# A change to a kernel

A Trainium2 kernel in raw Bass. Each change is traced through the code before it is run; then its result is given, and at the end why.

## The inputs

From the reference program:

~~~python
kernel_name = 'mk_seq_postln_d1_jaxref_r8_3d4cdb'
~~~

The reference program's inputs, by name, type and shape:

~~~text
L0_attn_hidden_states: float32 [4, 256, 512]
L0_attn_qkv_w: float32 [12288, 512]
L0_attn_out_w: float32 [512, 4096]
L0_attn_gate_w: float32 [4096, 512]
L0_attn_norm_w: float32 [4096]
L0_ffn_base_W: float32 [512, 512]
L0_ffn_base_b: float32 [512]
L0_ffn_router_W: float32 [15, 512]
L0_ffn_router_b: float32 [15]
L0_ffn_A: float32 [8, 16, 512]
L0_ffn_B: float32 [8, 512, 16]
L0_ffn_expert_map: int32 [15]
~~~

## The kernel

This version passes the check below.

~~~python
import numpy as np
import concourse.bass as bass
from concourse import mybir
from concourse.alu_op_type import AluOpType as ALU
from contextlib import ExitStack
FP32 = mybir.dt.float32
FP32R = mybir.dt.float32r
I32 = mybir.dt.int32
ACT = mybir.ActivationFunctionType
AX = mybir.AxisListType
P = 128
BATCH, SEQ, HID = 4, 256, 512
TOK = BATCH * SEQ
TT = TOK // P
HEADS, BLOCK = 32, 32
KT = HID // P
HG = 4
GROUPS = HEADS // HG
W = 512
SC = SEQ + P
NEXP, NROUTE, RANK = 8, 15, 16
AR = NEXP * RANK + 16
SCALING = 2.0
EPS = 1e-5
CHUNKS = (["q", "k", "v", "v", "v", "v", "g"] + ["q", "k", "o", "o", "o", "o", "g"]
          + ["q", "k", "g"] + ["q", "k", "g"])
NCH = len(CHUNKS)
QCH = [0, 7, 14, 17]
KCH = [1, 8, 15, 18]
GCH = [6, 13, 16, 19]
VCH, OCH = 2, 9
SPLITS = [range(first, gate + 1) for first, gate in zip((VCH, OCH, QCH[2], QCH[3]), GCH)]
AHEAD = 10
RAW = 5
XCH = 2 * KT
TAIL_OCH, BASECH, BCH = 0, 4, 8
CONSTS = 7
NSTREAM = GROUPS * NCH + AHEAD
PROJ = ["q"] * 2 + ["k"] * 2 + ["v"] * TT + ["g"] * 2 + (["q"] * 2 + ["k"] * 2 + ["g"] * 2) * 3
NPROJ = len(PROJ)
NSILU = sum(j != "g" for j in PROJ)
NGATE = NPROJ - NSILU
QJOB, KJOB, GJOB, VJOB = [0, 14, 20, 26], [2, 16, 22, 28], [12, 18, 24, 30], 4
WARMUP = 11
DVE_X = 3
TAIL_BANK = [4, 5, 2, 3, 0, 1, 6, 7]
FFN_BANK = [2, 3, 0, 1, 7, 2, 3, 0]
def silu_no(i):
    return sum(j != "g" for j in PROJ[:i])
def gate_no(i):
    return sum(j == "g" for j in PROJ[:i])
def build(nc, stream, xt, x, decay, norm_w, base_b, lora_router, router_b, expert_map, ident_in, ones_in, fresh_in, out):
    ctx = ExitStack()
    with ctx:
        def sb(name, shape, dt=FP32):
            return ctx.enter_context(nc.sbuf_tensor(name, shape, dt))
        def sem(name):
            return ctx.enter_context(nc.semaphore(name))
        raw = sb("raw", [P, RAW, W])
        wh = sb("wh", [P, AHEAD, W], FP32R)
        wl = sb("wl", [P, AHEAD, W], FP32R)
        xh = sb("xh", [P, KT, TOK], FP32R)
        xl = sb("xl", [P, KT, TOK], FP32R)
        q2 = sb("q2", [P, 2, TOK], FP32R)
        qh, ql = q2[:, 0, :], q2[:, 1, :]
        kh = sb("kh", [P, TOK], FP32R)
        kl = sb("kl", [P, TOK], FP32R)
        vh = sb("vh", [P, TT, W], FP32R)
        vl = sb("vl", [P, TT, W], FP32R)
        s2 = sb("s2", [P, 2, BATCH, SC], FP32R)
        sh, sl = s2[:, 0, :, :], s2[:, 1, :, :]
        yh = sb("yh", [P, HG, TOK], FP32R)
        yl = sb("yl", [P, HG, TOK], FP32R)
        sig = sb("sig", [P, 2, W])
        gate = sb("gate", [P, 2, W])
        sfull = sb("sfull", [P, 2, W])
        sq = sb("sq", [P, 2, W])
        bb = sq[:, 0, :]
        sqacc = sb("sqacc", [P, 2, W])
        acc = sb("acc", [P, TT, HID])
        dec = sb("dec", [P, 2, SEQ])
        nw = sb("nw", [P, HEADS])
        ident = sb("ident", [P, P])
        ones = sb("ones", [P, 2])
        ar = sb("ar", [P, KT, AR])
        arh = sb("arh", [P, KT, AR], FP32R)
        arl = sb("arl", [P, KT, AR], FP32R)
        rb = sb("rb", [P, NROUTE])
        emap = sb("emap", [P, NROUTE], I32)
        fresh = sb("fresh", [P, HG * NROUTE])
        route = sb("route", [P, NEXP, NROUTE])
        rms = sb("rms", [P, TT])
        meansq = sb("meansq", [P, TT])
        warm = sb("warm", [P, TT])
        half_power = sb("half_power", [P, TT])
        stat = sb("stat", [P, 2 * TT, 6])
        mv = sb("mv", [P, 2 * TT, 2])
        var_eps = sb("var_eps", [P, 2 * TT])
        neg_mean = sb("neg_mean", [P, 2 * TT])
        rstd = sb("rstd", [P, 2 * TT])
        shift = sb("shift", [P, 2 * TT])
        prob = sb("prob", [P, HG, NROUTE])
        red = sb("red", [P, HG])
        top = sb("top", [P, HG, NEXP])
        above = sb("above", [P, HG, NROUTE])
        equal = sb("equal", [P, HG, NROUTE])
        taken = sb("taken", [P, HG, NROUTE])
        wexp = sfull[:, :, :].rearrange("p a n -> p (a n)")[:, 0:HG * NEXP * NROUTE]\
            .rearrange("p (t e i) -> p t e i", t=HG, e=NEXP)
        wsum = sb("wsum", [P, HG, NEXP])
        hw = sig[:, 0, :].rearrange("p (t n) -> p t n", t=HG)
        ps = ctx.enter_context(nc.psum_tensor("ps", [P, 8, W], FP32))
        PROJ_B, S_B, AO_B = 0, 4, 6
        x_in = [sem(f"x_in{i}") for i in range(XCH)]
        zeros_set, x_hi, x_lo = sem("zeros_set"), sem("x_hi"), sem("x_lo")
        raw_in = [sem(f"raw_in{i}") for i in range(RAW)]
        bias_in = sem("bias_in")
        dec_in = [sem(f"dec_in{i}") for i in range(2)]
        const_in = sem("const_in")
        stored = [sem(f"stored{t}") for t in range(TT)]
        split_hi, split_lo = sem("split_hi"), sem("split_lo")
        ar_hi, ar_lo = sem("ar_hi"), sem("ar_lo")
        proj_done, sig_done, silu_full = sem("proj_done"), sem("sig_done"), sem("silu_full")
        silu_hi, silu_lo, gate_done = sem("silu_hi"), sem("silu_lo"), sem("gate_done")
        s_parts = sem("s_parts")
        s_done, s_full, s_hi, s_lo = sem("s_done"), sem("s_full"), sem("s_hi"), sem("s_lo")
        att_done, sq_done, sq_added = sem("att_done"), sem("sq_done"), sem("sq_added")
        att_part, att_full = sem("att_part"), sem("att_full")
        y_full, y_hi, y_lo = sem("y_full"), sem("y_hi"), sem("y_lo")
        o_done, o_added = sem("o_done"), sem("o_added")
        ss_done, meansq_done, rms_done, power_set = sem("ss_done"), sem("meansq_done"), sem("rms_done"), sem("power_set")
        acc_scaled, x_added, last_added, x1_done, stats_done = sem("acc_scaled"), sem("x_added"), sem("last_added"), sem("x1_done"), sem("stats_done")
        affine_done, ln1_done, bias_added = sem("affine_done"), sem("ln1_done"), sem("bias_added")
        pool_step = sem("pool_step")
        tr_done, tr_hi, tr_lo = sem("tr_done"), sem("tr_hi"), sem("tr_lo")
        hl_done, shifted, exp_done, hw_done = sem("hl_done"), sem("shifted"), sem("exp_done"), sem("hw_done")
        ht_done, ht_hi, ht_lo = sem("ht_done"), sem("ht_hi"), sem("ht_lo")
        ffn_done, ffn_read, out_ready = sem("ffn_done"), sem("ffn_read"), sem("out_ready")
        ffn_copied, ffn_added = sem("ffn_copied"), sem("ffn_added")
        dve_step = sem("dve_step")
        block = ctx.enter_context(nc.Block())
        def half(i):
            return slice(i * W, i * W + W)
        def tile(t):
            return slice(t * P, t * P + P)
        def att_banks(e, c0, c1):
            return ps[:, S_B + 2 * e:S_B + 2 * e + 2, c0:c1]
        def by_batch(ap):
            return ap.rearrange("p (b n) -> p b n", b=2)
        def f32(ap):
            return ap.bitcast(FP32)
        @block.sync
        def _(sp):
            def load(m):
                sp.dma_start(raw[:, m % RAW, :], stream[m]).then_inc(raw_in[m % RAW], 16)
            load(0)
            for c in range(XCH):
                sp.dma_start(acc[:, c, :], xt[c]).then_inc(x_in[c], 16)
            for m in range(1, RAW):
                load(m)
            for m in range(RAW, AHEAD):
                sp.wait_ge(split_lo, m - RAW + 1)
                load(m)
            for dst, src in ((nw[:, :], norm_w), (ident[:, :], ident_in), (ones[:, :], ones_in),
                             (rb[:, :], router_b.partition_broadcast(P)),
                             (emap[:, :], expert_map.partition_broadcast(P)), (ar[:, :, :], lora_router),
                             (fresh[:, :], fresh_in.partition_broadcast(P))):
                sp.dma_start(dst, src).then_inc(const_in, 16)
            with sp.Fori(0, GROUPS) as g:
                for j in range(NCH):
                    m0 = AHEAD + j
                    sp.wait_ge(split_lo, g * NCH + (m0 - RAW + 1))
                    src = stream[bass.ds(g * NCH + m0, 1), :, :].rearrange("a p n -> p (a n)")
                    sp.dma_start(raw[:, m0 % RAW, :], src).then_inc(raw_in[m0 % RAW], 16)
            for t in range(TT):
                m = NSTREAM + t
                if t == RAW:
                    sp.wait_ge(sq_added, 2 + 2 * HEADS)
                    sp.dma_start(bb, base_b.partition_broadcast(P)).then_inc(bias_in, 16)
                if t < RAW:
                    sp.wait_ge(split_lo, m - RAW + 1)
                else:
                    sp.wait_ge(x1_done, t - RAW + 1)
                sp.dma_start(raw[:, m % RAW, :], x[tile(t), :]).then_inc(raw_in[m % RAW], 16)
            for t in range(TT):
                sp.wait_ge(out_ready, t + 1)
                sp.dma_start(out[tile(t), :], acc[:, t, :]).then_inc(stored[t], 16)
            for t in range(TT):
                sp.wait_ge(stored[t], 16)
        def hl_bank(f, b):
            return ps[:, 6 - 2 * f + b, 0:2 * AR].rearrange("p (t n) -> p t n", t=2)
        def arrived(eng, g, m0):
            eng.wait_ge(raw_in[m0 % RAW], g * (16 * NCH // RAW) + 16 * (m0 // RAW + 1))
        @block.scalar
        def _(act):
            def load_decay(h, slot):
                src = decay[bass.ds(h, 1), :, :].rearrange("a p n -> p (a n)")
                act.dma_start(dec[:, slot, :], src).then_inc(dec_in[slot], 16)
            def split_chunk(g, u):
                arrived(act, g, AHEAD + u)
                s = CHUNKS[:u].count("g")
                if CHUNKS[u] != "o":
                    jobs = {"q": QJOB[s] + 2, "k": KJOB[s] + 2, "v": VJOB + TT, "g": GJOB[s] + 2}[CHUNKS[u]]
                    act.wait_ge(proj_done, g * NPROJ + jobs)
                elif not isinstance(g, int):
                    act.wait_ge(o_done, g * TT)
                nc.scalar.activation(wh[:, u % AHEAD, :], raw[:, (AHEAD + u) % RAW, :], ACT.Copy)\
                    .then_inc(split_hi, 1)
            def front(g, i):
                n = silu_no(i)
                act.wait_ge(proj_done, g * NPROJ + (i + 1))
                if n >= 2 or not isinstance(g, int):
                    act.wait_ge(silu_lo, g * NSILU + (n - 1))
                nc.scalar.activation(sig[:, n % 2, :], ps[:, PROJ_B + i % 4, :], ACT.Sigmoid).then_inc(sig_done, 1)
            def back(g, i, dst):
                n = silu_no(i)
                act.wait_ge(silu_full, g * NSILU + (n + 1))
                nc.scalar.activation(dst, sig[:, n % 2, :], ACT.Copy).then_inc(silu_hi, 1)
            def gate_half(g, s, e):
                i = GJOB[s] + e
                act.wait_ge(proj_done, g * NPROJ + (i + 1))
                if s > 0 or not isinstance(g, int):
                    act.wait_ge(y_lo, g * (2 * HG) + (2 * (s - 1) + e + 1))
                nc.scalar.activation(gate[:, e, :], ps[:, PROJ_B + i % 4, :], ACT.Sigmoid).then_inc(gate_done, 1)
            def scores(g, s, batches):
                for b in batches:
                    act.wait_ge(s_full, g * (HG * BATCH) + (s * BATCH + b + 1))
                    nc.scalar.activation(sh[:, b, :], sfull[:, b % 2, 0:SC], ACT.Copy).then_inc(s_hi, 1)
            def attention(g, s):
                r = (s - 1) % HG
                for e in range(2):
                    act.wait_ge(att_done, g * (2 * HG) + (2 * (s - 1) + e + 1))
                    nc.scalar.activation(by_batch(sfull[:, e, 0:SEQ]), att_banks(e, SEQ, SC), ACT.Copy)\
                        .then_inc(att_part, 1)
                for e in range(2):
                    a = 2 * (s - 1) + e
                    act.wait_ge(att_full, g * (2 * HG) + (a + 1))
                    if a >= 2 or not isinstance(g, int) or g > 0:
                        act.wait_ge(sq_added, g * (2 * HG) + (a + 1))
                    nc.scalar.activation(by_batch(sq[:, e, :]), att_banks(e, 0, SEQ), ACT.Square).then_inc(sq_done, 1)
                for e in range(2):
                    act.wait_ge(y_full, g * (2 * HG) + (2 * (s - 1) + e + 1))
                    nc.scalar.activation(yh[:, r, half(e)], gate[:, e, :], ACT.Copy).then_inc(y_hi, 1)
            def group(g, first):
                for s in range(HG):
                    q, k = QJOB[s], KJOB[s]
                    front(g, q)
                    front(g, q + 1)
                    back(g, q, qh[:, half(0)])
                    front(g, k)
                    back(g, q + 1, qh[:, half(1)])
                    front(g, k + 1)
                    back(g, k, kh[:, half(0)])
                    back(g, k + 1, kh[:, half(1)])
                    if s == 0 and first:
                        for m in range(GCH[0], AHEAD):
                            split_first(m)
                    if s < 2:
                        split_chunk(g, QCH[s])
                        split_chunk(g, KCH[s])
                    if s > 0 or not first:
                        attention(g, s)
                    if s == 0:
                        for t in range(TT):
                            front(g, VJOB + t)
                            if t:
                                back(g, VJOB + t - 1, vh[:, t - 1, :])
                        back(g, VJOB + TT - 1, vh[:, TT - 1, :])
                    gate_half(g, s, 0)
                    gate_half(g, s, 1)
                    scores(g, s, range(BATCH))
                    load_decay(g * HG + (s + 2), s % 2)
                    for u in SPLITS[s]:
                        split_chunk(g, u)
            act.wait_ge(power_set, 1)
            nc.scalar.activation(warm[:, :], half_power[:, :], ACT.Sigmoid)
            def split_first(m):
                arrived(act, 0, m)
                nc.scalar.activation(wh[:, m, :], raw[:, m % RAW, :], ACT.Copy).then_inc(split_hi, 1)
            split_first(0)
            for c in range(XCH):
                act.wait_ge(x_in[c], 16)
                nc.scalar.activation(xh[:, c % KT, half(c // KT)], acc[:, c, :], ACT.Copy).then_inc(x_hi, 1)
            load_decay(0, 0)
            load_decay(1, 1)
            for m in range(1, GCH[0]):
                split_first(m)
            group(0, True)
            with act.Fori(1, GROUPS) as g:
                group(g, False)
            attention(GROUPS, 0)
            def scale_acc(t):
                nc.scalar.activation(acc[:, t, :], acc[:, t, :], ACT.Copy, scale=rms[:, t:t + 1]).then_inc(acc_scaled, 1)
            def normalize(n, done):
                act.wait_ge(affine_done, n + 1)
                nc.scalar.activation(acc[:, n % TT, :], acc[:, n % TT, :], ACT.Identity, scale=rstd[:, n:n + 1],
                                     bias=shift[:, n:n + 1]).then_inc(done, 1)
            def transposed(t):
                act.wait_ge(tr_done, t + 1)
                nc.scalar.activation(xh[:, :, tile(t)], ps[:, 4 + t % 2, :].rearrange("p (k n) -> p k n", k=KT),
                                     ACT.Copy).then_inc(tr_hi, 1)
            def exponent(f):
                act.wait_ge(shifted, f + 1)
                nc.scalar.activation(prob[:, :, :], prob[:, :, :], ACT.Exp).then_inc(exp_done, 1)
            def lora_transposed(f):
                act.wait_ge(ht_done, f + 1)
                nc.scalar.activation(qh[:, half(f)], ps[:, 6, :], ACT.Copy).then_inc(ht_hi, 1)
            def copy_ffn(t):
                act.wait_ge(ffn_done, t + 1)
                nc.scalar.activation(raw[:, t, :], ps[:, FFN_BANK[t], :], ACT.Copy).then_inc(ffn_copied, 1)
            nc.scalar.activation(arh[:, :, :], ar[:, :, :], ACT.Copy).then_inc(ar_hi, 1)
            act.wait_ge(rms_done, 1)
            act.wait_ge(o_added, GROUPS * TT)
            for t in range(DVE_X, TT):
                scale_acc(t)
            normalize(0, ln1_done)
            normalize(1, ln1_done)
            transposed(0)
            transposed(1)
            normalize(2, ln1_done)
            normalize(3, ln1_done)
            transposed(2)
            transposed(3)
            normalize(4, ln1_done)
            normalize(5, ln1_done)
            transposed(4)
            transposed(5)
            normalize(6, ln1_done)
            normalize(7, ln1_done)
            transposed(6)
            transposed(7)
            exponent(0)
            lora_transposed(0)
            exponent(1)
            for t in range(4):
                copy_ffn(t)
            lora_transposed(1)
            for t in range(TT):
                normalize(TT + t, out_ready)
            for i in range(2):
                act.wait_ge(dec_in[i], 16 * (HEADS // 2 + 1))
        @block.vector
        def _(dve):
            def minus(dst, full, hi):
                return nc.vector.tensor_tensor(dst, full, f32(hi), ALU.subtract)
            def split_chunk(g, u):
                dve.wait_ge(split_hi, g * NCH + (AHEAD + u + 1))
                minus(wl[:, u % AHEAD, :], raw[:, (AHEAD + u) % RAW, :], wh[:, u % AHEAD, :])\
                    .then_inc(split_lo, 1)
            def front(g, i):
                n = silu_no(i)
                dve.wait_ge(sig_done, g * NSILU + (n + 1))
                nc.vector.tensor_tensor(sig[:, n % 2, :], ps[:, PROJ_B + i % 4, :], sig[:, n % 2, :], ALU.mult)\
                    .then_inc(silu_full, 1)
            def back(g, i, hi, lo):
                n = silu_no(i)
                dve.wait_ge(silu_hi, g * NSILU + (n + 1))
                minus(lo, sig[:, n % 2, :], hi).then_inc(silu_lo, 1)
            def mask(g, s, b):
                n = s * BATCH + b
                if n >= 2 or not isinstance(g, int):
                    dve.wait_ge(s_lo, g * (HG * BATCH) + (n - 1))
                dve.wait_ge(s_done, g * (HG * BATCH) + (n + 1))
                full, part = sfull[:, b % 2, :], ps[:, S_B + b, :]
                nc.vector.tensor_tensor(full[:, SEQ:W].rearrange("p (a n) -> p a n", a=2),
                                        part[:, SEQ:W].rearrange("p (a n) -> p a n", a=2),
                                        dec[:, s % 2, 0:P].unsqueeze(1).broadcast_to([P, 2, P]), ALU.mult)
                nc.vector.tensor_tensor(full[:, 0:SEQ], part[:, 0:SEQ], dec[:, s % 2, :], ALU.mult)\
                    .then_inc(s_parts, 1)
                dve.wait_ge(s_parts, g * (HG * BATCH) + (n + 1))
                nc.vector.tensor_tensor(full[:, SEQ:SC], full[:, SEQ:SC], full[:, SC:W], ALU.add).then_inc(s_full, 1)
            def scores_lo(g, s, b):
                dve.wait_ge(s_hi, g * (HG * BATCH) + (s * BATCH + b + 1))
                minus(sl[:, b, :], sfull[:, b % 2, 0:SC], sh[:, b, :]).then_inc(s_lo, 1)
            def scores(g, s):
                dve.wait_ge(dec_in[s % 2], g * (16 * HG // 2) + 16 * (s // 2 + 1))
                if s > 0 or not isinstance(g, int):
                    dve.wait_ge(att_full, g * (2 * HG) + 2 * s)
                for b in (0, 2):
                    mask(g, s, b)
                    mask(g, s, b + 1)
                    scores_lo(g, s, b)
                    scores_lo(g, s, b + 1)
            def attention(g, s):
                r = (s - 1) % HG
                for e in range(2):
                    dve.wait_ge(att_part, g * (2 * HG) + (2 * (s - 1) + e + 1))
                    nc.vector.tensor_tensor(att_banks(e, P, SEQ), att_banks(e, P, SEQ), by_batch(sfull[:, e, 0:SEQ]),
                                            ALU.add).then_inc(att_full, 1)
                for e in range(2):
                    a = 2 * (s - 1) + e
                    dve.wait_ge(sq_done, g * (2 * HG) + (a + 1))
                    dve.wait_ge(gate_done, g * NGATE + (a + 1))
                    h = g * HG + (s - 1)
                    scale = nw[:, h:h + 1] if isinstance(h, int) else nw[:, bass.ds(h, 1)]
                    nc.vector.scalar_tensor_tensor(out=by_batch(gate[:, e, :]), in0=att_banks(e, 0, SEQ), scalar=scale,
                                                   in1=by_batch(gate[:, e, :]), op0=ALU.mult, op1=ALU.mult)\
                        .then_inc(y_full, 1)
                for e in range(2):
                    a = 2 * (s - 1) + e
                    dve.wait_ge(sq_added, g * (2 * HG) + (a + 1))
                    nc.vector.tensor_tensor(sqacc[:, e, :], sqacc[:, e, :], sq[:, e, :], ALU.add)\
                        .then_inc(sq_added, 1)
                    dve.wait_ge(y_hi, g * (2 * HG) + (a + 1))
                    minus(yl[:, r, half(e)], gate[:, e, :], yh[:, r, half(e)]).then_inc(y_lo, 1)
            def output(g, t):
                dve.wait_ge(o_done, g * TT + (t - TT + 1))
                dve.wait_ge(o_added, g * TT + (t + 1 - TT))
                nc.vector.tensor_tensor(acc[:, t, :], acc[:, t, :], ps[:, AO_B + t % 2, :], ALU.add)\
                    .then_inc(o_added, 1)
            def group(g, first):
                for s in range(HG):
                    q, k = QJOB[s], KJOB[s]
                    front(g, q)
                    front(g, q + 1)
                    back(g, q, qh[:, half(0)], ql[:, half(0)])
                    front(g, k)
                    back(g, q + 1, qh[:, half(1)], ql[:, half(1)])
                    front(g, k + 1)
                    back(g, k, kh[:, half(0)], kl[:, half(0)])
                    back(g, k + 1, kh[:, half(1)], kl[:, half(1)])
                    if s == 0 and first:
                        for m in range(GCH[0], AHEAD):
                            split_first(m)
                    if s == 1 and not first:
                        output(g, 0)
                        output(g, 1)
                    if s < 2:
                        split_chunk(g, QCH[s])
                        split_chunk(g, KCH[s])
                    if s == 1 and not first:
                        for t in range(2, TT):
                            output(g, t)
                    if s == 1 and first:
                        dve.wait_ge(const_in, CONSTS * 16)
                    if s > 0 or not first:
                        attention(g, s)
                    if s == 0:
                        for t in range(TT):
                            front(g, VJOB + t)
                            if t:
                                back(g, VJOB + t - 1, vh[:, t - 1, :], vl[:, t - 1, :])
                        back(g, VJOB + TT - 1, vh[:, TT - 1, :], vl[:, TT - 1, :])
                    scores(g, s)
                    for u in SPLITS[s]:
                        split_chunk(g, u)
            def split_first(m):
                dve.wait_ge(split_hi, m + 1)
                minus(wl[:, m, :], raw[:, m % RAW, :], wh[:, m, :]).then_inc(split_lo, 1)
            nc.vector.memset(f32(sh[:, 0, :]), 0.0).then_inc(zeros_set, 1)
            split_first(0)
            for c in range(XCH):
                dve.wait_ge(x_hi, c + 1)
                minus(xl[:, c % KT, half(c // KT)], acc[:, c, :], xh[:, c % KT, half(c // KT)]).then_inc(x_lo, 1)
            for m in range(1, GCH[0]):
                split_first(m)
            group(0, True)
            with dve.Fori(1, GROUPS) as g:
                group(g, False)
            attention(GROUPS, 0)
            steps = [0]
            dve.wait_ge(ar_hi, 1)
            minus(arl[:, :, :], ar[:, :, :], arh[:, :, :]).then_inc(ar_lo, 1)
            def link(ins):
                steps[0] += 1
                ins.then_inc(dve_step, 1)
                dve.wait_ge(dve_step, steps[0])
            def moments(n):
                link(nc.vector.bn_stats(stat[:, n, :], acc[:, n % TT, :]))
                nc.vector.bn_aggr(mv[:, n, :], stat[:, n, :]).then_inc(stats_done, 1)
            def first_residual(t):
                if t < DVE_X:
                    dve.wait_ge(last_added, t + 1)
                    arrived(dve, 0, NSTREAM + t)
                    nc.vector.scalar_tensor_tensor(out=acc[:, t, :], in0=acc[:, t, :], scalar=rms[:, t:t + 1],
                                                   in1=raw[:, (NSTREAM + t) % RAW, :], op0=ALU.mult, op1=ALU.add)\
                        .then_inc(x1_done, 1)
                else:
                    dve.wait_ge(o_done, (GROUPS - 1) * TT + t + 1)
                    dve.wait_ge(x_added, t + 1 - DVE_X)
                    nc.vector.scalar_tensor_tensor(out=acc[:, t, :], in0=ps[:, TAIL_BANK[t], :],
                                                   scalar=rms[:, t:t + 1], in1=acc[:, t, :],
                                                   op0=ALU.mult, op1=ALU.add).then_inc(x1_done, 1)
                dve.wait_ge(x1_done, t + 1)
                moments(t)
            def transposed(t):
                dve.wait_ge(tr_hi, t + 1)
                minus(xl[:, :, tile(t)], ps[:, 4 + t % 2, :].rearrange("p (k n) -> p k n", k=KT),
                      xh[:, :, tile(t)]).then_inc(tr_lo, 1)
            def router(f):
                dve.wait_ge(hl_done, f + 1)
                each = [P, HG, NROUTE]
                for b in range(2):
                    lg = hl_bank(f, b)[:, :, NEXP * RANK:NEXP * RANK + NROUTE]
                    link(nc.vector.tensor_tensor(prob[:, 2 * b:2 * b + 2, :], lg,
                                                 rb[:, :].unsqueeze(1).broadcast_to([P, 2, NROUTE]), ALU.add))
                link(nc.vector.tensor_reduce(red[:, :], prob[:, :, :], AX.X, ALU.max))
                nc.vector.tensor_tensor(prob[:, :, :], prob[:, :, :], red[:, :].unsqueeze(2).broadcast_to(each),
                                        ALU.subtract).then_inc(shifted, 1)
                dve.wait_ge(exp_done, f + 1)
                link(nc.vector.tensor_reduce(red[:, :], prob[:, :, :], AX.X, ALU.add))
                link(nc.vector.reciprocal(red[:, :], red[:, :]))
                link(nc.vector.tensor_tensor(prob[:, :, :], prob[:, :, :],
                                             red[:, :].unsqueeze(2).broadcast_to(each), ALU.mult))
                for q in range(HG):
                    link(nc.vector.max(top[:, q, :], prob[:, q, :]))
                eighth = top[:, :, NEXP - 1:NEXP].broadcast_to(each)
                link(nc.vector.tensor_tensor(above[:, :, :], prob[:, :, :], eighth, ALU.is_gt))
                link(nc.vector.tensor_tensor(equal[:, :, :], prob[:, :, :], eighth, ALU.is_equal))
                link(nc.vector.tensor_reduce(red[:, :], above[:, :, :], AX.X, ALU.add))
                link(nc.vector.tensor_tensor_scan(taken[:, :, :].rearrange("p t n -> p (t n)"), fresh[:, :],
                                                  equal[:, :, :].rearrange("p t n -> p (t n)"), 0.0,
                                                  ALU.mult, ALU.add))
                link(nc.vector.tensor_tensor(taken[:, :, :], taken[:, :, :],
                                             red[:, :].unsqueeze(2).broadcast_to(each), ALU.add))
                link(nc.vector.scalar_tensor_tensor(out=equal[:, :, :], in0=taken[:, :, :], scalar=float(NEXP),
                                                    in1=equal[:, :, :], op0=ALU.is_le, op1=ALU.mult))
                link(nc.vector.tensor_tensor(above[:, :, :], above[:, :, :], equal[:, :, :], ALU.add))
                link(nc.vector.tensor_tensor(prob[:, :, :], prob[:, :, :], above[:, :, :], ALU.mult))
                link(nc.vector.tensor_tensor(wexp[:, :, :, :],
                                             prob[:, :, :].unsqueeze(2).broadcast_to([P, HG, NEXP, NROUTE]),
                                             route[:, :, :].unsqueeze(1).broadcast_to([P, HG, NEXP, NROUTE]), ALU.mult))
                link(nc.vector.tensor_reduce(wsum[:, :, :], wexp[:, :, :, :], AX.X, ALU.add))
                for b in range(2):
                    two = slice(2 * b, 2 * b + 2)
                    nc.vector.tensor_tensor(
                        hw[:, two, :].rearrange("p t (e r) -> p t e r", e=NEXP),
                        hl_bank(f, b)[:, :, 0:NEXP * RANK].rearrange("p t (e r) -> p t e r", e=NEXP),
                        wsum[:, two, :].unsqueeze(3).broadcast_to([P, 2, NEXP, RANK]), ALU.mult).then_inc(hw_done, 1)
            def lora_transposed(f):
                dve.wait_ge(ht_hi, f + 1)
                minus(ql[:, half(f)], ps[:, 6, :], qh[:, half(f)]).then_inc(ht_lo, 1)
            def second_residual(t):
                dve.wait_ge(ffn_done, t + 1)
                dve.wait_ge(bias_added, t + 1)
                nc.vector.tensor_tensor(acc[:, t, :], acc[:, t, :], ps[:, FFN_BANK[t], :], ALU.add).then_inc(ffn_read, 1)
            def second_moments(t):
                if t < 4:
                    dve.wait_ge(ffn_added, t + 1)
                else:
                    dve.wait_ge(ffn_read, t - 3)
                moments(TT + t)
            for e in range(NEXP):
                link(nc.vector.tensor_scalar(route[:, e, :], emap[:, :], float(e), SCALING, ALU.is_equal, ALU.mult))
            dve.wait_ge(ss_done, 1)
            nc.vector.tensor_scalar(meansq[:, :], ps[:, 7, 0:TT], 1.0 / (HEADS * P), EPS, ALU.mult, ALU.add)\
                .then_inc(meansq_done, 1)
            for t in range(DVE_X):
                dve.wait_ge(o_done, (GROUPS - 1) * TT + t + 1)
                dve.wait_ge(o_added, GROUPS * TT)
                nc.vector.tensor_tensor(acc[:, t, :], acc[:, t, :], ps[:, TAIL_BANK[t], :], ALU.add)\
                    .then_inc(last_added, 1)
            dve.wait_ge(rms_done, 1)
            for t in range(4):
                first_residual(t)
            transposed(0)
            transposed(1)
            first_residual(4)
            first_residual(5)
            transposed(2)
            transposed(3)
            first_residual(6)
            first_residual(7)
            for t in range(4, TT):
                transposed(t)
            router(0)
            lora_transposed(0)
            router(1)
            second_moments(0)
            lora_transposed(1)
            for t in range(1, 4):
                second_moments(t)
            for t in range(4, TT):
                second_residual(t)
                second_moments(t)
        @block.gpsimd
        def _(pool):
            steps = [0]
            def link(ins):
                steps[0] += 1
                ins.then_inc(pool_step, 1)
                pool.wait_ge(pool_step, steps[0])
            def affine(n):
                pool.wait_ge(stats_done, n + 1)
                nc.gpsimd.tensor_scalar(neg_mean[:, n:n + 1], mv[:, n, 0:1], -1.0, None, ALU.mult)
                link(nc.gpsimd.tensor_scalar(var_eps[:, n:n + 1], mv[:, n, 1:2], EPS, None, ALU.add))
                link(nc.gpsimd.tensor_tensor(rstd[:, n:n + 1], var_eps[:, n:n + 1], half_power[:, 0:1], ALU.pow))
                nc.gpsimd.tensor_tensor(shift[:, n:n + 1], neg_mean[:, n:n + 1], rstd[:, n:n + 1], ALU.mult)\
                    .then_inc(affine_done, 1)
            def add_x(t):
                m = NSTREAM + t
                pool.wait_ge(acc_scaled, t + 1 - DVE_X)
                arrived(pool, 0, m)
                nc.gpsimd.tensor_tensor(acc[:, t, :], acc[:, t, :], raw[:, m % RAW, :], ALU.add).then_inc(x_added, 1)
            def add_bias(t):
                pool.wait_ge(bias_in, 16)
                pool.wait_ge(tr_done, t + 1)
                nc.gpsimd.tensor_tensor(acc[:, t, :], acc[:, t, :], bb, ALU.add).then_inc(bias_added, 1)
            nc.gpsimd.memset(half_power[:, :], -0.5).then_inc(power_set, 1)
            nc.gpsimd.memset(sqacc[:, :, :], 0.0).then_inc(sq_added, 2)
            pool.wait_ge(x_lo, XCH)
            nc.gpsimd.memset(acc[:, :, :], 0.0).then_inc(o_added, TT)
            pool.wait_ge(power_set, 1)
            pool.wait_ge(const_in, CONSTS * 16)
            pool.wait_ge(meansq_done, 1)
            nc.gpsimd.tensor_tensor(rms[:, :], meansq[:, :], half_power[:, :], ALU.pow).then_inc(rms_done, 1)
            add_x(3)
            for t in range(TT):
                affine(t)
                if t + 4 < TT:
                    add_x(t + 4)
            for t in range(TT):
                add_bias(t)
            for t in range(4):
                pool.wait_ge(ffn_copied, t + 1)
                pool.wait_ge(bias_added, t + 1)
                nc.gpsimd.tensor_tensor(acc[:, t, :], acc[:, t, :], raw[:, t, :], ALU.add).then_inc(ffn_added, 1)
            for t in range(TT):
                affine(TT + t)
        @block.tensor
        def _(pe):
            def mm3(dst, wt, mv_, start, stop):
                nc.tensor.matmul(dst, wt[0], mv_[0], start=start, stop=False)
                nc.tensor.matmul(dst, wt[0], mv_[1], start=False, stop=False)
                return nc.tensor.matmul(dst, wt[1], mv_[0], start=False, stop=stop)
            def chunk_ready(g, n):
                pe.wait_ge(split_lo, g * NCH + (n + 1))
            def bank_free(g, i):
                j, back = (i - 4, 0) if i >= 4 else (i - 4 + NPROJ, 1)
                if back and isinstance(g, int):
                    return
                if PROJ[j] == "g":
                    pe.wait_ge(gate_done, g * NGATE + (gate_no(j) + 1 - back * NGATE))
                else:
                    pe.wait_ge(silu_full, g * NSILU + (silu_no(j) + 1 - back * NSILU))
            def project(g, i, c, e, ready=None):
                bank_free(g, i)
                r = c % AHEAD
                for k in range(KT):
                    if ready is not None:
                        ready(k)
                    last = mm3(ps[:, PROJ_B + i % 4, :], (wh[:, r, tile(k)], wl[:, r, tile(k)]),
                               (xh[:, k, half(e)], xl[:, k, half(e)]), k == 0, k == KT - 1)
                last.then_inc(proj_done, 1)
            def first_projection():
                bank = ps[:, PROJ_B, :]
                pe.wait_ge(split_hi, 1)
                for k in range(KT):
                    pe.wait_ge(x_hi, k + 1)
                    nc.tensor.matmul(bank, wh[:, 0, tile(k)], xh[:, k, half(0)], start=k == 0, stop=False)
                    if k == 0:
                        pe.wait_ge(split_lo, 1)
                    nc.tensor.matmul(bank, wl[:, 0, tile(k)], xh[:, k, half(0)], start=False, stop=False)
                for k in range(KT):
                    pe.wait_ge(x_lo, k + 1)
                    last = nc.tensor.matmul(bank, wh[:, 0, tile(k)], xl[:, k, half(0)], start=False, stop=k == KT - 1)
                last.then_inc(proj_done, 1)
            def both_halves(g, i, c):
                chunk_ready(g, c)
                project(g, i, c, 0)
                project(g, i + 1, c, 1)
            def values(g):
                for k in range(KT):
                    chunk_ready(g, VCH + k)
                for t in range(TT):
                    i = VJOB + t
                    bank_free(g, i)
                    for k in range(KT):
                        r = (VCH + k) % AHEAD
                        last = mm3(ps[:, PROJ_B + i % 4, :], (xh[:, k, tile(t)], xl[:, k, tile(t)]),
                                   (wh[:, r, :], wl[:, r, :]), k == 0, k == KT - 1)
                    last.then_inc(proj_done, 1)
            def scores(g, s, batches):
                pe.wait_ge(silu_lo, g * NSILU + (silu_no(KJOB[s] + 1) + 1))
                for b in batches:
                    if b % 2 == 0 and (s > 0 or not isinstance(g, int)):
                        pe.wait_ge(y_full, g * (2 * HG) + (2 * (s - 1) + b // 2 + 1))
                    q0 = b * SEQ
                    mm3(ps[:, S_B + b, 0:SEQ], (kh[:, q0:q0 + P], kl[:, q0:q0 + P]),
                        (qh[:, q0:q0 + SEQ], ql[:, q0:q0 + SEQ]), True, True)
                    nc.tensor.matmul(ps[:, S_B + b, SEQ:W], kh[:, q0 + P:q0 + SEQ], q2[:, :, q0 + P:q0 + SEQ],
                                     start=True, stop=False)
                    nc.tensor.matmul(ps[:, S_B + b, SEQ:SC], kl[:, q0 + P:q0 + SEQ], qh[:, q0 + P:q0 + SEQ],
                                     start=False, stop=True).then_inc(s_done, 1)
            def attention(g, s):
                r = (s - 1) % HG
                hs = slice(r * P, r * P + P)
                if s == 1:
                    pe.wait_ge(silu_lo, g * NSILU + (silu_no(VJOB + TT - 1) + 1))
                pe.wait_ge(s_lo, g * (HG * BATCH) + s * BATCH)
                for e in range(2):
                    if e and s == 1 and not isinstance(g, int):
                        pe.wait_ge(o_added, g * TT + TT)
                    for b in (2 * e, 2 * e + 1):
                        bank = ps[:, S_B + b, :]
                        mm3(bank[:, 0:SEQ], (vh[:, 2 * b, hs], vl[:, 2 * b, hs]),
                            (sh[:, b, 0:SEQ], sl[:, b, 0:SEQ]), True, False)
                        nc.tensor.matmul(bank[:, P:SC], vh[:, 2 * b + 1, hs], s2[:, :, b, SEQ:SC],
                                         start=False, stop=False, skip_group_check=True)
                        last = nc.tensor.matmul(bank[:, P:SEQ], vl[:, 2 * b + 1, hs], sh[:, b, SEQ:SC],
                                                start=False, stop=True)
                    last.then_inc(att_done, 1)
            def output(g, t):
                if t < 2:
                    pe.wait_ge(y_lo, g * (2 * HG))
                else:
                    pe.wait_ge(o_added, g * TT + (t - 1))
                for hh in range(HG):
                    r = (OCH + hh) % AHEAD
                    last = mm3(ps[:, AO_B + t % 2, :], (yh[:, hh, tile(t)], yl[:, hh, tile(t)]),
                               (wh[:, r, :], wl[:, r, :]), hh == 0, hh == HG - 1)
                last.then_inc(o_done, 1)
            def group(g, first):
                for s in range(HG):
                    if s == 0 and first:
                        first_projection()
                        project(g, 1, 0, 1, ready=lambda k: pe.wait_ge(x_lo, KT + k + 1))
                    else:
                        both_halves(g, QJOB[s], QCH[s])
                    both_halves(g, KJOB[s], KCH[s])
                    if s == 1 and not first:
                        chunk_ready(g, OCH + HG - 1)
                        pe.wait_ge(s_full, g * (HG * BATCH) + BATCH)
                        for t in range(TT):
                            output(g, t)
                    if s > 0 or not first:
                        attention(g, s)
                    if s == 0:
                        values(g)
                    chunk_ready(g, GCH[s])
                    project(g, GJOB[s], GCH[s], 0)
                    project(g, GJOB[s] + 1, GCH[s], 1)
                    scores(g, s, range(BATCH))
            pe.wait_ge(zeros_set, 1)
            for _ in range(WARMUP):
                nc.tensor.matmul(ps[:, 7, 0:SC], sh[:, 0, 0:P], sh[:, 0, :], start=True, stop=True)
            group(0, True)
            with pe.Fori(1, GROUPS) as g:
                group(g, False)
            def tail_output(t, heads):
                for hh in heads:
                    last = mm3(ps[:, TAIL_BANK[t], :], (yh[:, hh, tile(t)], yl[:, hh, tile(t)]),
                               (wh[:, TAIL_OCH + hh, :], wl[:, TAIL_OCH + hh, :]), hh == 0, hh == HG - 1)
                return last
            def sum_of_squares():
                pe.wait_ge(sq_added, 2 + 2 * HEADS)
                pe.wait_ge(y_full, 2 * HEADS)
                for t in range(TT):
                    last = nc.tensor.matmul(ps[:, 7, t:t + 1], sqacc[:, t // 4, tile(t % 4)], ones[:, 0:1],
                                            start=True, stop=True)
                last.then_inc(ss_done, 1)
            def transposed(t):
                pe.wait_ge(ln1_done, t + 1)
                if t >= 2:
                    pe.wait_ge(tr_lo, t - 1)
                for k in range(KT):
                    last = nc.tensor.transpose(ps[:, 4 + t % 2, tile(k)], acc[:, t, tile(k)], ident[:, :])
                last.then_inc(tr_done, 1)
            def router_and_lora(f):
                if f:
                    pe.wait_ge(tr_lo, TT)
                else:
                    pe.wait_ge(x1_done, TT)
                for q in range(4):
                    t = 4 * f + q
                    pe.wait_ge(tr_lo, t + 1)
                    for k in range(KT):
                        last = mm3(hl_bank(f, q // 2)[:, q % 2, :], (xh[:, k, tile(t)], xl[:, k, tile(t)]),
                                   (arh[:, k, :], arl[:, k, :]), k == 0, k == KT - 1)
                last.then_inc(hl_done, 1)
            def base(t):
                pe.wait_ge(tr_lo, t + 1)
                if t < 4:
                    pe.wait_ge(x1_done, t + 3)
                elif t == 4:
                    pe.wait_ge(hw_done, 2)
                else:
                    pe.wait_ge(ffn_copied, t - 4)
                for k in range(KT):
                    mm3(ps[:, FFN_BANK[t], :], (xh[:, k, tile(t)], xl[:, k, tile(t)]),
                        (wh[:, BASECH + k, :], wl[:, BASECH + k, :]), k == 0, False)
            def lora(t):
                mm3(ps[:, FFN_BANK[t], :], (qh[:, tile(t)], ql[:, tile(t)]), (wh[:, BCH, :], wl[:, BCH, :]),
                    False, True).then_inc(ffn_done, 1)
            def lora_transposed(f):
                pe.wait_ge(hw_done, 2 * f + 2)
                for q in range(4):
                    last = nc.tensor.transpose(ps[:, 6, tile(q)], hw[:, q, :], ident[:, :])
                last.then_inc(ht_done, 1)
            pe.wait_ge(y_lo, 2 * (HEADS - 1))
            chunk_ready(GROUPS, TAIL_OCH + HG - 1)
            pe.wait_ge(silu_full, GROUPS * NSILU)
            first_heads = range(HG - 1)
            tail_output(4, first_heads)
            tail_output(5, first_heads)
            pe.wait_ge(gate_done, GROUPS * NGATE)
            tail_output(2, first_heads)
            attention(GROUPS, 0)
            tail_output(3, first_heads)
            pe.wait_ge(y_full, 2 * HEADS - 1)
            tail_output(0, first_heads)
            sum_of_squares()
            tail_output(1, first_heads)
            pe.wait_ge(y_lo, 2 * HEADS)
            for t in range(6):
                tail_output(t, [HG - 1]).then_inc(o_done, 1)
            pe.wait_ge(meansq_done, 1)
            tail_output(6, range(HG)).then_inc(o_done, 1)
            transposed(0)
            tail_output(7, range(HG)).then_inc(o_done, 1)
            transposed(1)
            pe.wait_ge(ar_lo, 1)
            chunk_ready(GROUPS, BCH)
            base(0)
            transposed(2)
            transposed(3)
            base(1)
            transposed(4)
            transposed(5)
            base(2)
            transposed(6)
            transposed(7)
            router_and_lora(0)
            base(3)
            router_and_lora(1)
            lora_transposed(0)
            base(4)
            pe.wait_ge(ht_lo, 1)
            for t in range(4):
                lora(t)
            base(5)
            lora_transposed(1)
            base(6)
            pe.wait_ge(ht_lo, 2)
            lora(4)
            lora(5)
            lora(6)
            base(7)
            lora(7)
def decay_tables():
    f = np.float32
    base = f(1.0 / 2.0 ** (8.0 / HEADS))
    factor = f(1.0 - 1 / (32 - 1 + 1e-05) + 1e-05)
    slope = (base ** (np.arange(HEADS, dtype=f) + f(1)) * factor).astype(np.float64)
    d = np.arange(SEQ)[None, :] - np.arange(P)[:, None]
    table = np.where(d >= 0, np.exp(-slope[:, None, None] * np.maximum(d, 0)), 0.0).astype(f)
    return np.concatenate([table, table[:2]], axis=0)
def kernel(L0_attn_hidden_states, L0_attn_qkv_w, L0_attn_out_w, L0_attn_gate_w, L0_attn_norm_w, L0_ffn_base_W,
           L0_ffn_base_b, L0_ffn_router_W, L0_ffn_router_b, L0_ffn_A, L0_ffn_B, L0_ffn_expert_map):
    from concourse import bacc
    from concourse.bass_utils import run_bass_kernel_spmd
    x = np.ascontiguousarray(L0_attn_hidden_states).reshape(TOK, HID)
    qkv = np.asarray(L0_attn_qkv_w).reshape(HEADS, 3, P, KT, P)
    gate = np.asarray(L0_attn_gate_w).reshape(HEADS, P, KT, P)
    def per_head(w):
        return w.transpose(0, 3, 2, 1).reshape(HEADS, P, W)
    wq, wk, wg = per_head(qkv[:, 0]), per_head(qkv[:, 1]), per_head(gate)
    wv = qkv[:, 2].reshape(GROUPS, HG, P, KT, P).transpose(0, 3, 4, 1, 2).reshape(GROUPS, KT, P, W)
    wo = np.asarray(L0_attn_out_w).reshape(HID, HEADS, P).transpose(1, 2, 0)
    xt = x.reshape(2, W, KT, P).transpose(0, 2, 3, 1).reshape(XCH, P, W)
    chunks = []
    for g in range(GROUPS):
        place = {"q": 0, "k": 0, "g": 0, "v": 0, "o": 0}
        for kind in CHUNKS:
            n = place[kind]
            place[kind] += 1
            if kind == "v":
                chunks.append(wv[g, n])
            elif kind == "o":
                chunks.append(wo[HG * (g - 1) + n] if g else np.zeros_like(wo[0]))
            else:
                chunks.append({"q": wq, "k": wk, "g": wg}[kind][HG * g + n])
    chunks += list(wo[HEADS - HG:])
    chunks += list(np.asarray(L0_ffn_base_W).reshape(HID, KT, P).transpose(1, 2, 0))
    chunks.append(np.asarray(L0_ffn_B).transpose(0, 2, 1).reshape(NEXP * RANK, HID))
    chunks.append(np.zeros_like(wo[0]))
    lora_router = np.zeros((P, KT, AR), np.float32)
    lora_router[:, :, :NEXP * RANK] = np.asarray(L0_ffn_A).reshape(NEXP * RANK, KT, P).transpose(2, 1, 0)
    lora_router[:, :, NEXP * RANK:NEXP * RANK + NROUTE] = \
        np.asarray(L0_ffn_router_W).reshape(NROUTE, KT, P).transpose(2, 1, 0)
    fresh = np.ones((HG, NROUTE), np.float32)
    fresh[:, 0] = 0.0
    arrays = {
        "stream": np.stack(chunks), "xt": xt, "x": x, "decay": decay_tables(),
        "norm_w": np.asarray(L0_attn_norm_w).reshape(HEADS, P).T,
        "base_b": np.asarray(L0_ffn_base_b), "lora_router": lora_router, "router_b": np.asarray(L0_ffn_router_b),
        "expert_map": np.asarray(L0_ffn_expert_map),
        "ident_in": np.eye(P, dtype=np.float32), "ones_in": np.ones((P, 2), np.float32), "fresh_in": fresh.reshape(-1),
    }
    arrays = {n: np.ascontiguousarray(a) for n, a in arrays.items()}
    nc = bacc.Bacc("TRN2", target_bir_lowering=False, num_devices=1, dynamic_dma_scratch_size=1024)
    args = {n: nc.dram_tensor(n, a.shape, mybir.dt.from_np(a.dtype), kind="ExternalInput").ap()
            for n, a in arrays.items()}
    out = nc.dram_tensor("out", (TOK, HID), FP32, kind="ExternalOutput").ap()
    build(nc, out=out, **args)
    r = run_bass_kernel_spmd(nc, [arrays], core_ids=[0])
    return r.results[0]["out"].reshape(L0_attn_hidden_states.shape)
~~~

## The check

Each version is built for the chip and then run in the instruction-level simulator with its race detector on. The run must end, and the outputs must be finite and agree with the reference within bounds. A version can fail by a data race, a semaphore race, a deadlock, NaN or inf, wrong values, a read of memory that it has not written, or a refusal by the build. The simulator fills memory that was never written with NaN and refuses most reads of bytes that still belong to an earlier tile.

## Change 1, to the kernel above

~~~diff
--- before.py
+++ after.py
@@ -166,7 +166,7 @@
                              (emap[:, :], expert_map.partition_broadcast(P)), (ar[:, :, :], lora_router),
                              (fresh[:, :], fresh_in.partition_broadcast(P))):
                 sp.dma_start(dst, src).then_inc(const_in, 16)
-            with sp.Fori(0, GROUPS) as g:
+            for g in range(0, GROUPS):
                 for j in range(NCH):
                     m0 = AHEAD + j
                     sp.wait_ge(split_lo, g * NCH + (m0 - RAW + 1))
@@ -286,7 +286,7 @@
             for m in range(1, GCH[0]):
                 split_first(m)
             group(0, True)
-            with act.Fori(1, GROUPS) as g:
+            for g in range(1, GROUPS):
                 group(g, False)
             attention(GROUPS, 0)
             def scale_acc(t):
@@ -455,7 +455,7 @@
             for m in range(1, GCH[0]):
                 split_first(m)
             group(0, True)
-            with dve.Fori(1, GROUPS) as g:
+            for g in range(1, GROUPS):
                 group(g, False)
             attention(GROUPS, 0)
             steps = [0]
@@ -735,7 +735,7 @@
             for _ in range(WARMUP):
                 nc.tensor.matmul(ps[:, 7, 0:SC], sh[:, 0, 0:P], sh[:, 0, :], start=True, stop=True)
             group(0, True)
-            with pe.Fori(1, GROUPS) as g:
+            for g in range(1, GROUPS):
                 group(g, False)
             def tail_output(t, heads):
                 for hh in heads:
~~~

### Trace

1. The diff, hunk by hunk.
 - `sync`: `sp.Fori(0, GROUPS)` becomes a Python `range`. It touches the `stream` index, `raw` slots, `split_lo` waits and `raw_in` increments.
 - `scalar`: groups 1..7 become a Python loop. This covers `wh`, `sig`, `gate`, `sfull`, `sq`, `yh`, `sh` and `dec` loads.
 - `vector`: the same for `wl`, `sig`, `sfull`, `gate`, `yl`, `acc`.
 - `tensor`: the same for all eight PSUM banks.
 In every hunk `g` changes from a loop register value to an `int`.

2. Sync hunk: does the index form survive an int? `stream[bass.ds(g * NCH + m0, 1), :, :]` takes an integer start. `load_decay` already calls `bass.ds(h, 1)` with an int in group 0. The last trip, g=7, j=19, gives m=7*20+29=169, below NSTREAM=170. The waits are the same arithmetic, and no `isinstance` test sits here. Closed.

3. Other hunks: `isinstance(g, int)` was true only for group 0 and for calls with `GROUPS`. Now it is true for g=1..7. The affected guards are `o_done` in ACT `split_chunk`; `silu_lo` in `front` for n<2; `y_lo` in `gate_half` at s=0; `s_lo` in `mask` for n<2; `att_full` in DVE `scores` at s=0; the back branch of `bank_free`; `y_full` in PE `scores` at s=0; and `o_added` in PE `attention` at s=1, e=1. The `sq_added` guard has `or g > 0`, so it stays. The `nw` scale selects a plain int slice, which is legal.

4. ACT `front`, n=0, g=1: may Sigmoid overwrite `sig` slot 0 before the old `minus` reads it? That reader is n=22, job 28. PE `scores(0, 3)` waits for `silu_lo` of job 29 before `s_done`; DVE `mask` waits `s_done` and leads to `s_full`, and ACT `scores` waits `s_full` before reaching group 1. The chain orders it without the dropped wait. Closed.

5. ACT `split_chunk` of "o" at g=1, u=9..12 writes `wh` slots 9,0,1,2, read by PE `output(1, t)`. ACT reaches it after `attention(1, 1)`, which waits `att_done`; PE issues those matmuls after all outputs, and the Trainium skill's TensorE page has MATMULs start and complete in program order. Closed.

6. PE `bank_free(1, i)` for i=0..3: `if back and isinstance(g, int): return` now returns. NPROJ=32, so the earlier users of banks 0..3 are jobs 28..31 of group 0. Jobs 28 and 29 are k jobs, and PE already waited on their `silu_lo` in `scores(0, 3)`. Banks 0 and 1 close.

7. Banks 2 and 3 held gate jobs 30 and 31, read by ACT in `gate_half(0, 3, e)`: `nc.scalar.activation(gate[:, e, :], ps[:, PROJ_B + i % 4, :], ACT.Sigmoid)`. Does anything put that read before PE's job 2 of group 1? The lost wait was `gate_done` >= 1*8+7-8=7, then 8. After job 31 PE runs `scores(0, 3)`, waiting on `silu_lo` and on `y_full` 5 and 6, which belong to s=2 gates. Then `both_halves(1, 0, 0)` waits `split_lo` 21 and `both_halves(1, 2, 1)` waits 22. Those are u=10 and u=11, split in SPLITS[1], well before s=3. None follows `gate_half(0, 3, ...)`. So the `start` matmul of job 2 writes bank 2 unordered with ACT's read of it; bank 3 likewise. This is a data race on every schedule in the ordering sense, repeated for each g.

8. PE `attention(g, 1)`, e=1: the removed wait was `o_added` >= g*8+8. `output(g, 7)` only waited g*8+6. `o_added` begins at 8 from the memset, so that covers t=0..5. DVE adds t=6 and t=7 still read banks 6 and 7 (`AO_B + t % 2`). PE proceeds through e=0, banks 4 and 5, with `s_lo` already met, then writes bank 6 for b=2 with `start=True`. Nothing orders this after DVE's read. A second race, and the PSUM page of the Trainium skill names a same-bank, same-quadrant overlap as a collision error.

9. PE `scores` at s=0: banks 4..7 against reads in `attention(g, 0)`. `values` waits `silu_full` of V jobs, which DVE issues after `y_full`; this leans on DVE program order. `gate_half` at s=0 similarly leans on later `silu_lo`. `mask` and DVE `scores` lose waits on DVE's own work. These are weaker suspicions and need no decision.

10. Could it hang or be refused instead? Only waits disappear and increments are unchanged, so no new cycle arises. Unrolling changes no operand shape or memory.

11. Ranking: the bank 2/3 reuse comes first, entering group 1; the bank 6/7 reuse follows at s=1. Wrong sums might result, but the unordered accesses are met first by the race detector. The forecast is a data race in PSUM.

Verdict before the run: it fails with a data race (chance of passing: 3 in 100).

### Result

The version failed with a data race.

~~~text
PsumBankConflict: PSUM bank conflict (core 0): PE WRITE(ps) and the earlier Activation READ(ps) both use PSUM bank 2, partitions 0-31, and nothing orders them: the earlier instruction is Activation instruction #126 and engine PE is only synchronized with Activation instructions through #123.
Prior Instruction I-736 : ACT Activation wait:S[y_lo]>=5 out=[dt.float32@gate_set:[[1024, 128], [1, 512]]] in=[dt.float32@ps_set+1024:[[4096, 128], [1, 512]], 0, 1, 0] func=ActivationFunctionType.Sigmoid  update:S[gate_done]++1
Current Instruction I-6846 :  PE Matmult wait:S[split_lo]>=22 out=[dt.float32@ps_set+1024:[[4096, 128], [1, 512]]] in=[dt.float32r@xh_set:[[4096, 128], [1, 512]], dt.float32r@wh_set+512:[[5120, 128], [1, 128]]] start_tensor_calc=True stop_tensor_calc=False tile_size=(128, 128) tile_position=(0, 0) 
~~~

## Trying a fix

Step 7 found it: PE's write, `split_lo` >= 22, is job 2 of group 1 in bank 2; Activation's read, `y_lo` >= 5, is `gate_half(0, 3, 0)`. Every first-group guard in step 3 needs a test of group number, restoring all lost waits, step 8's included.

~~~diff
--- before.py
+++ after.py
@@ -203,5 +203,5 @@
                     jobs = {"q": QJOB[s] + 2, "k": KJOB[s] + 2, "v": VJOB + TT, "g": GJOB[s] + 2}[CHUNKS[u]]
                     act.wait_ge(proj_done, g * NPROJ + jobs)
-                elif not isinstance(g, int):
+                elif g > 0:
                     act.wait_ge(o_done, g * TT)
                 nc.scalar.activation(wh[:, u % AHEAD, :], raw[:, (AHEAD + u) % RAW, :], ACT.Copy)\
@@ -210,5 +210,5 @@
                 n = silu_no(i)
                 act.wait_ge(proj_done, g * NPROJ + (i + 1))
-                if n >= 2 or not isinstance(g, int):
+                if n >= 2 or g > 0:
                     act.wait_ge(silu_lo, g * NSILU + (n - 1))
                 nc.scalar.activation(sig[:, n % 2, :], ps[:, PROJ_B + i % 4, :], ACT.Sigmoid).then_inc(sig_done, 1)
@@ -220,5 +220,5 @@
                 i = GJOB[s] + e
                 act.wait_ge(proj_done, g * NPROJ + (i + 1))
-                if s > 0 or not isinstance(g, int):
+                if s > 0 or g > 0:
                     act.wait_ge(y_lo, g * (2 * HG) + (2 * (s - 1) + e + 1))
                 nc.scalar.activation(gate[:, e, :], ps[:, PROJ_B + i % 4, :], ACT.Sigmoid).then_inc(gate_done, 1)
@@ -359,5 +359,5 @@
             def mask(g, s, b):
                 n = s * BATCH + b
-                if n >= 2 or not isinstance(g, int):
+                if n >= 2 or g > 0:
                     dve.wait_ge(s_lo, g * (HG * BATCH) + (n - 1))
                 dve.wait_ge(s_done, g * (HG * BATCH) + (n + 1))
@@ -375,5 +375,5 @@
             def scores(g, s):
                 dve.wait_ge(dec_in[s % 2], g * (16 * HG // 2) + 16 * (s // 2 + 1))
-                if s > 0 or not isinstance(g, int):
+                if s > 0 or g > 0:
                     dve.wait_ge(att_full, g * (2 * HG) + 2 * s)
                 for b in (0, 2):
@@ -628,5 +628,5 @@
             def bank_free(g, i):
                 j, back = (i - 4, 0) if i >= 4 else (i - 4 + NPROJ, 1)
-                if back and isinstance(g, int):
+                if back and g == 0:
                     return
                 if PROJ[j] == "g":
@@ -674,5 +674,5 @@
                 pe.wait_ge(silu_lo, g * NSILU + (silu_no(KJOB[s] + 1) + 1))
                 for b in batches:
-                    if b % 2 == 0 and (s > 0 or not isinstance(g, int)):
+                    if b % 2 == 0 and (s > 0 or g > 0):
                         pe.wait_ge(y_full, g * (2 * HG) + (2 * (s - 1) + b // 2 + 1))
                     q0 = b * SEQ
@@ -690,5 +690,5 @@
                 pe.wait_ge(s_lo, g * (HG * BATCH) + s * BATCH)
                 for e in range(2):
-                    if e and s == 1 and not isinstance(g, int):
+                    if e and s == 1 and g > 0:
                         pe.wait_ge(o_added, g * TT + TT)
                     for b in (2 * e, 2 * e + 1):
~~~

Groups 1 to 7 regain the waits of the passing kernel, with the same counts: job 2 of group 1 waits for `gate_done` >= 7, and job 3 for 8. Group 0 still skips them, and all loops stay unrolled. No new wait or memory arises, so deadlock is unlikely. The remaining risk is some difference between a register loop and unrolled code that the first race hid, such as an ordering at the loop's back edge. Chance of passing: 93 in 100.

The patched version passed the check.

The pass confirms that the unrolled loops run clean once all eight guards test the group number; no register-loop ordering was missing. It was not run on a chip. The patch cures the fault: it restores the original waits, keeps all four unrolled loops and gives up no part of the change. No hunk was tested alone, so neither step 8's race nor the need for each other wait is proven by the run. The try's claim that every guard needs the test is too strong: by steps 4 and 5, other waits already order what the guards in ACT `front` and `split_chunk` protect.

## Why change 1 failed

A group may start a bank only after the previous group's last reader of that bank is ordered before it. The rule comes from the PSUM page of the Trainium skill: the hardware does not arbitrate between engines, and a TensorE write that overlaps a ScalarE read in one bank and quadrant raises an error and can return wrong data. Before the change a loop register made `isinstance(g, int)` false, so `bank_free` emitted its wait. The run does not show whether the two accesses would overlap in time on a chip.

The trace in hindsight. Step 7 decided it, down to the lost `gate_done` wait and the `split_lo` wait that could not replace it. Its bank 3 twin, jobs 31 and 3, was never reported on its own.

Nor was the second fault of step 8, though its count holds: `output(g, 7)` waits only for g*8+6, covering the adds of t=0 to 5, so t=6 and t=7 are not ordered before banks 6 and 7 are rewritten. The patched version lacks that fault, since it restores `pe.wait_ge(o_added, g * TT + TT)` for `g` above 0. Step 9 left its weaker suspicions undecided; the patched version restores those waits too, so its pass does not settle them.

To carry over. When a register loop is unrolled into a Python loop, find every `isinstance(g, int)` guard that stood for "first group" and recount which cross-group waits vanish, above all those that free a PSUM bank.
